# A change to a kernel

A Trainium2 kernel in raw Bass. Each change is traced through the code before it is run; then its result is given, and at the end why.

## The inputs

From the reference program:

~~~python
kernel_name = 'mk_conv_attn_hybrid_d2_conv_nhwc96_667c4a'
~~~

The reference program's inputs, by name, type and shape:

~~~text
x: float32 [8, 64, 64, 96]
L0_conv_in_proj_w: float32 [384, 96]
L0_conv_conv_w: float32 [192, 1, 3, 3]
L0_conv_conv_b: float32 [192]
L0_conv_x_proj_weight: float32 [4, 38, 192]
L0_conv_dt_projs_weight: float32 [4, 192, 6]
L0_conv_dt_projs_bias: float32 [4, 192]
L0_conv_A_logs: float32 [768, 16]
L0_conv_Ds: float32 [768]
L0_conv_ln_w: float32 [192]
L0_conv_ln_b: float32 [192]
L0_conv_out_proj_w: float32 [96, 192]
L1_attn_Wqkv: float32 [96, 288]
L1_attn_bqkv: float32 [288]
L1_attn_Wff: float32 [96, 96]
L1_attn_bff: float32 [96]
L1_ffn_W1: float32 [384, 96]
L1_ffn_b1: float32 [384]
L1_ffn_W2: float32 [96, 384]
L1_ffn_b2: float32 [96]
~~~

## The kernel

This version passes the check below. Parts that the changes do not touch are left out, as marked.

~~~python
from contextlib import ExitStack
import concourse.bass as bass
import numpy as np
# ... lines 4 to 9 stand in the diff
AX_X = mybir.AxisListType.X
P = 128
B, H, W, D = 8, 64, 64, 96
L = H * W
DI, NS, RANK, K = 192, 16, 6, 4
DLO, DHI = 128, DI - 128
T = 512
NCH = L // T
GD = P // NS
NBLK = DI // 32
# ... lines 20 to 22 left out
ROWS = T // W
TT = L // P
QT = T // P
WP = W + 2
FF = 4 * D
FM = FF // P
HEADS = 6
EPS_GN, EPS_LN = 1e-5, 1e-5
# ... lines 31 to 37 stand in the diff
    with ctx:
        def sb(name, shape, dt=F32):
            return ctx.enter_context(nc.sbuf_tensor(name, shape, dt))
        def sem(name):
            return ctx.enter_context(nc.semaphore(name))
        ident = sb("ident", [P, P])
        gmat = sb("gmat", [D, D])
        wconv = sb("wconv", [D, 9, 2 * P])
        wz = sb("wz", [D, DI])
# ... lines 47 to 49 left out
        dtb = sb("dtb", [P, 2, K])
        c30 = sb("c30", [P, 1])
        one = sb("one", [P, 1])
        eps5 = sb("eps5", [P, 1])
        negA = sb("negA", [P, K, NGRP])
        dsum = sb("dsum", [P, 2])
        dsk = sb("dsk", [P, 2, K])
# ... lines 57 to 63 stand in the diff
        wqkv = sb("wqkv", [D + 1, 3 * D])
        wqt = sb("wqt", [D, D + 1])
        wff = sb("wff", [D, D])
        bff = sb("bff", [P, D])
        hmask = sb("hmask", [D, D])
        w1q = sb("w1q", [D, FF], F8)
        w2q = sb("w2q", [P, FM, D], F8)
        b1q8 = sb("b1q8", [P, FM], F8)
# ... lines 72 to 84 stand in the diff
            return ps[:, i, :]
        class Carve:
            def __init__(self):
                self.at = 0
            def __call__(self, n, rows=P):
                v = arena[0:rows, self.at:self.at + n]
# ... lines 91 to 93 left out
        w_loaded, w_prep, w_fold, w_foldc = sem("w_loaded"), sem("w_prep"), sem("w_fold"), sem("w_foldc")
        w_act, passed = sem("w_act"), sem("passed")
        phase_done = sem("phase_done")
        x_loaded, xpose, xt_copied, gn_stat, gn_mean = sem("x_loaded"), sem("xpose"), sem("xt_copied"), sem("gn_stat"), sem("gn_mean")
        gn_v, gn_std, gn_nb, gn_nb2 = sem("gn_v"), sem("gn_std"), sem("gn_nb"), sem("gn_nb2")
# ... lines 99 to 107 stand in the diff
        e_v, e_v1, e_sqr, e_sd, e_xa, e_sm, e_smc = (sem("e_" + n) for n in ("v", "v1", "sqr", "sd", "xa", "sm", "smc"))
        e_tp, e_tc, e_at, e_x2 = (sem("e_" + n) for n in ("tp", "tc", "at", "x2"))
        f_tp, f_qx, f_h, f_y16, f_h16, f_qh, f_o, f_o16, f_s16, f_fin, stored = (
            sem("f_" + n) for n in ("tp", "qx", "h", "y16", "h16", "qh", "o", "o16", "s16", "fin", "stored"))
        block = ctx.enter_context(nc.Block())
        def wait_apart(eng, s, value):
            eng.wait_ge(s, value)
            eng.sem_inc(passed, 1)
# ... lines 116 to 127 stand in the diff
        w_dx = cvw(K * DI, RANK).rearrange("p (k d) -> p k d", d=DI)
        w_dt = cvw(K * DI, RANK).rearrange("p (k d) -> p k d", d=DI)
        w_1 = cvw(FF, D)
# ... lines 131 to 144 stand in the diff
        RDA, RH, RW = 3, 2, 4
        decay = [cv(2 * T).rearrange("p (a t) -> p a t", t=T) for _ in range(RDA)]
        hst = [cv(2 * T).rearrange("p (a t) -> p a t", t=T) for _ in range(RH)]
        wgt = [cv(2 * T).rearrange("p (a t) -> p a t", t=T) for _ in range(RW)]
        state = cv(NGRP)
        cv = Carve()
        cv(TT * D)
        x1 = cv(TT * D).rearrange("p (t d) -> p t d", d=D)
        dup_d, dup_a, dup_h = cv(DUPW), cv(DUPW), cv(DUPW)
        y_sh = cv(T, DHI)
        yv = [cv(T), cv(T, DHI)]
# ... lines 156 to 161 stand in the diff
        cv.at = TT * D
        cv(TT * D)
        cv(64)
        xa = cv(TT * (D + 1)).rearrange("p (t d) -> p t d", d=D + 1)
        cen = arena[:, 0:TT * D].rearrange("p (t d) -> p t d", d=D)
        sm = [cv(TT) for _ in range(4)]
# ... lines 168 to 184 left out
        def seq_rows(ap, r0):
            return ap.rearrange("p (w h) -> p h w", h=H)[:, bass.ds(r0, ROWS), :]
        STEPS = [(i, j) for i in range(4) for j in range(3)]
        SUMS = {}
        for i in range(4):
            SUMS.setdefault(3 * i + 5, []).append((3 * i, 3 * i + 1))
            SUMS.setdefault(3 * i + 6, []).append((3 * i + 2,))
# ... lines 192 to 203 stand in the diff
            def n(self, per, local):
                return self.b * (K * NCH * per) + (self.kk * NCH + self.c) * per + local
            def saved(self, local):
                return self.b * (K * (NCH - 1) * NSTEP) + self.kk * (NCH - 1) * NSTEP + local
        def chunks(eng, b, body, pre):
# ... lines 209 to 213 left out
            for kk in range(K):
                body(at(kk, 0, 0, kk == 0), at(kk, 1, 1), 0)
                with eng.Fori(0, (NCH - 2) // 2) as m:
                    body(at(kk, m * 2 + 1, 1), at(kk, m * 2 + 2, 0), 1)
                    body(at(kk, m * 2 + 2, 0), at(kk, m * 2 + 3, 1), 1)
# ... lines 219 to 225 stand in the diff
                     (xw_lo[:, :, 2 * P:], "xbc_lo"), (xw_hi[:, :, 2 * P:], "xbc_hi"),
                     (dtb[:].rearrange("p a k -> p (a k)"), "dtb"), (negA[:].rearrange("p k g -> p (k g)"), "alog"),
                     (dsk[:].rearrange("p a k -> p (a k)"), "dsk"), (cb, "cb"), (lnw, "lnw"), (lnb, "lnb"),
                     (wo[:, 0, :], "wo_lo"), (wo[0:DHI, 1, :], "wo_hi"), (wqkv, "wqkv"), (wqt, "wqt"), (wff, "wff"),
# ... lines 230 to 232 left out
            for dst, name in loads:
                sp.dma_start(dst if isinstance(dst, bass.AP) else dst[:, :], io[name]).then_inc(w_loaded, 16)
            sp.sem_inc(stored, 16)
            sp.drain().then_inc(phase_done, 1)
            sp.wait_ge(phase_done, ENGINES)
            def load_x(sp, b):
                for c in range(NCH):
                    sp.dma_start(xtok[:, c * QT:(c + 1) * QT, :], x_dram[bass.ds(b, 1), :, c * QT:(c + 1) * QT, :].rearrange("o p t d -> p (o t) d"))\
                        .then_inc(x_loaded, 16)
            with sp.Fori(0, nb) as b:
                load_x(sp, b)
                wait_apart(sp, x_loaded, (b * 2 + 1) * (16 * NCH))
                rendezvous(sp, b, 0)
                rendezvous(sp, b, 1)
# ... lines 247 to 264 stand in the diff
                wait_apart(sp, x_loaded, (b * 2 + 2) * (16 * NCH))
                rendezvous(sp, b, 3)
                with sp.Fori(0, NCH) as c:
                    sp.wait_ge(f_fin, b * NCH + c + 1)
                    sp.dma_start(out_dram[bass.ds(b, 1), :, bass.ds(c, 1), :, :].rearrange("o p c q d -> p (o c q) d"), fin)\
                        .then_inc(stored, 16)
                wait_apart(sp, stored, b * (16 * NCH) + 16 * NCH + 16)
# ... lines 272 to 278 stand in the diff
            pool.memset(eps5[:, :], EPS_GN).then_inc(w_prep, 1)
            pool.memset(xw_hi[:, :, 0:2 * P], 0.0).then_inc(w_prep, 1)
            pool.wait_ge(w_loaded, 16 * N_LOADS)
            for t in range(9):
                pool.tensor_tensor(wconv[:, t, 0:DLO], w_in[:, 0:DLO], w_cw[:, t, 0:DLO], ALU.mult).then_inc(w_prep, 1)
                for z in range(2):
                    pool.tensor_tensor(wconv[:, t, DLO + z * DHI:DLO + (z + 1) * DHI], w_in[:, DLO:DI], w_cw[:, t, DLO:DI],
                                       ALU.mult).then_inc(w_prep, 1)
# ... lines 287 to 307 stand in the diff
                        if s == 0:
                            pool.wait_ge(bc_copied, ch.n(2, 2))
                        if not (ch.first and s < RW):
                            pool.wait_ge(summed, ch.n(NSTEP, s - RW + 1))
# ... lines 312 to 321 stand in the diff
                    n = b * NCH + r
                    pool.wait_ge(d_aff, n * 2 + 2)
                    pool.wait_ge(d_sz, n * 2 + 2)
                    pool.tensor_tensor(yv[0], sqv[0], zv[0], ALU.mult).then_inc(d_g, 1)
                    pool.tensor_tensor(yv[1], sqv[1], zv[1], ALU.mult).then_inc(d_g, 1)
# ... lines 327 to 329 left out
        def _(act):
# ... lines 331 to 333 left out
            act.activation(negA[:], negA[:], ACT.Copy, scale=-1.0).then_inc(w_act, 1)
            act.activation(wz[:, :], w_in[:, DI:2 * DI], ACT.Copy).then_inc(w_act, 1)
            act.activation(nb30[:], dtb[:], ACT.Copy, scale=-1.0, bias=XCLAMP).then_inc(w_act, 1)
# ... lines 337 to 339 left out
            with act.Fori(0, nb) as b:
                for c in range(NCH):
                    act.wait_ge(xpose, b * NCH + c + 1)
                    act.activation(xT_img[:, ROWS * c + 1:ROWS * (c + 1) + 1, 1:W + 1],
                                   bank(c % 2)[0:D, :].rearrange("p (r w) -> p r w", w=W), ACT.Copy).then_inc(xt_copied, 1)
                act.wait_ge(gn_v, b * 5 + 5)
                act.activation(gsm[:, 3:4], gsm[:, 2:3], ACT.Sqrt).then_inc(gn_std, 1)
                act.wait_ge(gn_nb, b + 1)
                act.activation(xT_img[:, 1:H + 1, 1:W + 1], xT_img[:, 1:H + 1, 1:W + 1], ACT.Identity,
                               scale=gsm[:, 3:4], bias=gsm[:, 4:5]).then_inc(xt_copied, 1)
                rendezvous(act, b, 0)
                with act.Fori(0, NCH // 2) as r2:
                    for par in range(2):
# ... lines 353 to 355 left out
                        for z in range(2):
                            dst = dup_b[par][z][:, 0:ROWS * 2 * W].rearrange("p (r w) -> p r w", w=2 * W)
                            src = bank(2 * par + z).rearrange("p (r w) -> p r w", w=W)
                            for h in range(2):
                                act.activation(dst[:, :, h * W:(h + 1) * W], src, ACT.Silu, bias=cb[:, z:z + 1])\
                                    .then_inc(conv_silu, 1)
                rendezvous(act, b, 1)
                def clamp_exp(ch, z):
# ... lines 364 to 369 stand in the diff
                def square_log(ch, z):
# ... lines 371 to 376 stand in the diff
                        if z == 0:
                            act.wait_ge(drive_ready, ch.n(NGRP, -NGRP))
                        else:
# ... lines 380 to 388 stand in the diff
                    act.wait_ge(scan_done, ch.n(NGRP, 2 * s + 2))
                    col = 0 if ch.rev else T - 1
                    act.activation(state[:, 2 * s:2 * s + 2], hst[s % RH][:, :, col], ACT.Copy).then_inc(state_saved, 1)
                prev = {}
                def body(ch, nx, kind):
                    for s in range(NSTEP):
# ... lines 395 to 397 left out
                        for a in range(2):
                            act.activation(decay[s % RDA][:, a, :], bank(3 + a), ACT.Exp,
                                           scale=negA[:, ch.k, group(s, a):group(s, a) + 1]).then_inc(decay_ready, 1)
# ... lines 401 to 403 left out
                            if kind != 0:
                                p = Chunk(ch.b, ch.kk, ch.c - 1)
                                save_state(p, NSTEP - 1)
# ... lines 407 to 416 stand in the diff
                rendezvous(act, b, 2)
                with act.Fori(0, NCH) as r:
                    n = b * NCH + r
                    for dst, src in ((dup_d, y_d[:, :]), (dup_a, y_a), (dup_h, y_hi[:, :])):
                        d3 = dst[:, 0:ROWS * 2 * W].rearrange("p (r w) -> p r w", w=2 * W)
                        for h in range(2):
                            act.activation(d3[:, :, h * W:(h + 1) * W], seq_rows(src, r * ROWS), ACT.Copy).then_inc(d_dup, 1)
# ... lines 424 to 429 stand in the diff
                    act.wait_ge(d_cen, n * 2 + 2)
                    for z in range(2):
                        act.activation(sqv[z], yv[z], ACT.Square).then_inc(d_sq, 1)
                    act.wait_ge(d_var, n + 1)
                    act.activation(sd, bank(1), ACT.Sqrt, bias=eps5[:, :]).then_inc(d_std, 1)
                    act.wait_ge(d_yn, n * 2 + 2)
                    for z in range(2):
                        rr = P if z == 0 else DHI
                        act.activation(sqv[z], yv[z], ACT.Identity, scale=lnw[0:rr, z:z + 1], bias=lnb[0:rr, z:z + 1]).then_inc(d_aff, 1)
                    act.wait_ge(d_x1, n + 1)
                rendezvous(act, b, 3)
                for ln in range(2):
# ... lines 442 to 444 left out
                    act.activation(sm[1], sm[0], ACT.Sqrt, scale=1.0 / D, bias=eps5[:, :]).then_inc(e_sd, 1)
                    if ln == 0:
                        copies = [(g_sb, 0, D + 1, D + 1), (t1_sb, 1, D + 1, D), (kv_sb, 2, D, D), (n1_sb, 3, D, D), (m_sb, 4, D + 1, D)]
                        for i, (dst, bk, rows, cols) in enumerate(copies):
# ... lines 449 to 451 left out
                            act.activation(dst, bank(bk)[0:rows, 0:cols], ACT.Copy).then_inc(e_smc, 1)
                        with act.Fori(0, NCH) as c:
                            act.wait_ge(e_tp, b * NCH + c + 1)
                            act.activation(xaT, bank(5)[0:D + 1, :], ACT.Copy).then_inc(e_tc, 1)
                    else:
                        with act.Fori(0, NCH) as c:
                            n = b * NCH + c
                            wait_apart(act, f_tp, n + 1)
                            act.activation(qx, bank(0)[0:D, :], ACT.Copy, saturate=False).then_inc(f_qx, 1)
                            for m in range(FM):
                                act.wait_ge(f_h, n * FM + m + 1)
                                act.activation(y16[m], bank(1 + m), ACT.Copy).then_inc(f_y16, 1)
                            for m in range(FM):
                                act.wait_ge(f_y16, n * FM + m + 1)
                                act.activation(h16[m], y16[m], ACT.Relu, bias=b1q[:, m:m + 1]).then_inc(f_h16, 1)
                            act.wait_ge(f_o, n + 1)
                            act.activation(o16, bank(4)[:, 0:QT * D].rearrange("p (q d) -> p q d", d=D), ACT.Copy).then_inc(f_o16, 1)
                rendezvous(act, b, 4)
        @block.tensor
        def _(pe):
            pe.wait_ge(w_loaded, 16 * N_LOADS)
            for k in range(K):
                r0 = DHI * (k % 2)
                if k >= 2:
                    pe.wait_ge(w_foldc, 4 * (k - 1))
                pe.matmul(bank(2 * (k % 2))[:, 0:DI], w_dx[:, k, 0:DLO], w_dt[:, k, :], start=True, stop=True).then_inc(w_fold, 1)
# ... lines 478 to 481 left out
            with pe.Fori(0, nb) as b:
                pe.wait_ge(x_loaded, (b * 2 + 1) * (16 * NCH))
                for c in range(NCH):
                    if c >= 2:
                        pe.wait_ge(xt_copied, b * (NCH + 1) + c - 1)
                    for q in range(QT):
                        mm = pe.transpose(bank(c % 2)[0:D, q * P:(q + 1) * P], xtok[:, c * QT + q, :], ident[:, :])
                    mm.then_inc(xpose, 1)
                pe.wait_ge(gn_v, b * 5 + 2)
                pe.matmul(bank(2)[0:D, 0:2], gmat[:, :], gmv, start=True, stop=True).then_inc(gn_mean, 1)
                rendezvous(pe, b, 0)
                with pe.Fori(0, NCH // 2) as r2:
                    for par in range(2):
                        n = b * NCH + r2 * 2 + par
                        pe.wait_ge(conv_silu, n * 4 + 4)
                        for z in range(2):
                            for t in range(9):
                                dy, dx = t // 3, t % 3
                                mm = pe.matmul(bank(2 * par + z).rearrange("p (r w) -> p r w", w=W), wconv[:, t, z * P:(z + 1) * P],
                                               xT_img[:, bass.ds(r2 * (2 * ROWS) + (par * ROWS + dy), ROWS), dx:dx + W],
                                               start=(t == 0), stop=(t == 8))
                        mm.then_inc(conv_done, 1)
                rendezvous(pe, b, 1)
                def project(ch, z):
                    if z == 0 and not ch.first:
                        pe.wait_ge(bc_copied, ch.n(2, 0))
                    if z in (1, 2):
                        pe.wait_ge(m_done, ch.n(2, z))
                    if z == 3:
                        pe.wait_ge(bc_copied, ch.n(2, 1))
                    pe.matmul(bank(7), xw_lo[:, ch.k, z * P:(z + 1) * P], u_lo[:, ch.dir, bass.ds(ch.t0, T)], start=True, stop=False)
                    pe.matmul(bank(7), xw_hi[:, ch.k, z * P:(z + 1) * P], u_hi[:, bass.ds(ch.t0, T)], start=False, stop=True)\
                        .then_inc(pre_filled, 1)
# ... lines 515 to 517 left out
                def sum_states(ch, steps):
                    pe.wait_ge(weighted, ch.n(NSTEP, steps[-1] + 1))
                    for s in steps:
# ... lines 521 to 523 left out
                        for a in range(2):
                            blk = 2 * j + a
                            row = 32 * blk if blk < 4 else ch.r0 + 32 * (blk - 4)
                            mm = pe.matmul(bank(5 if blk < 4 else 6)[row:row + 32, :], gather[:, i, :], wgt[s % RW][:, a, :],
                                           start=(i == 0), stop=(i == 3))
                        mm.then_inc(summed, 1)
                def body(ch, nx, kind):
# ... lines 531 to 564 stand in the diff
                    pe.wait_ge(d_sq, n * 2 + 2)
                    pe.matmul(bank(1), avg[:, :], sqv[0], start=True, stop=False)
                    pe.matmul(bank(1), avg[0:DHI, :], sqv[1], start=False, stop=True).then_inc(d_var, 1)
                    pe.wait_ge(d_g, n * 2 + 2)
                    for q in range(QT):
                        pe.matmul(bank(4)[:, q * D:(q + 1) * D], yv[0][:, q * P:(q + 1) * P], wo[:, 0, :], start=True, stop=False)
                        mm = pe.matmul(bank(4)[:, q * D:(q + 1) * D], yv[1][:, q * P:(q + 1) * P], wo[0:DHI, 1, :], start=False, stop=True)
                    mm.then_inc(d_out, 1)
# ... lines 573 to 575 left out
                for t in range(TT):
                    mm = pe.matmul(bank(0)[0:D + 1, 0:D + 1], xa[:, t, :], xa[:, t, :], start=(t == 0), stop=(t == TT - 1))
                mm.then_inc(e_sm, 1)
# ... lines 579 to 586 left out
                for c in range(NCH):
# ... lines 588 to 590 left out
                    for q in range(QT):
                        mm = pe.transpose(bank(5)[0:D + 1, q * P:(q + 1) * P], xa[:, c * QT + q, :], ident[:, :])
                    mm.then_inc(e_tp, 1)
# ... lines 594 to 598 left out
                    for q in range(QT):
                        mm = pe.matmul(bank(6)[:, q * D:(q + 1) * D], xaT[:, q * P:(q + 1) * P], m_sb, start=True, stop=True)
                    mm.then_inc(e_at, 1)
                pe.wait_ge(e_xa, b * 3 + 3)
                for c in range(NCH):
                    n = b * NCH + c
                    for q in range(QT):
                        mm = pe.transpose(bank(0)[0:D, q * P:(q + 1) * P], xa[:, c * QT + q, 0:D], ident[:, :])
                    mm.then_inc(f_tp, 1)
# ... lines 608 to 616 stand in the diff
                                           start=(m == 0), stop=(m == FM - 1))
                    mm.then_inc(f_o, 1)
                rendezvous(pe, b, 4)
# ... lines 620 to 626 stand in the diff
                for bk, xw, r in ((2 * (k % 2), xw_lo, slice(0, P)), (2 * (k % 2) + 1, xw_hi, slice(r0, r0 + DHI))):
                    src = bank(bk)
# ... lines 629 to 639 stand in the diff
            dve.drain().then_inc(phase_done, 1)
            dve.wait_ge(phase_done, ENGINES)
            with dve.Fori(0, nb) as b:
                for c in range(NCH):
                    dve.wait_ge(xt_copied, b * (NCH + 1) + c + 1)
                    dve.bn_stats(gst[:, c, :], xT_img[:, ROWS * c + 1:ROWS * (c + 1) + 1, 1:W + 1]).then_inc(gn_stat, 1)
# ... lines 646 to 648 left out
                dve.scalar_tensor_tensor(gmv[:, 1:2], gmv[:, 0:1], gmv[:, 0:1], gmv[:, 1:2], ALU.mult, ALU.add).then_inc(gn_v, 1)
                dve.wait_ge(gn_mean, b + 1)
                dve.tensor_copy(gsm[:, 0:2], bank(2)[0:D, 0:2]).then_inc(gn_v, 1)
                dve.wait_ge(gn_v, b * 5 + 3)
                dve.scalar_tensor_tensor(gsm[:, 5:6], gsm[:, 0:1], gsm[:, 0:1], gsm[:, 1:2], ALU.mult, ALU.subtract).then_inc(gn_v, 1)
                dve.wait_ge(gn_v, b * 5 + 4)
                dve.tensor_scalar(gsm[:, 6:7], gsm[:, 5:6], -1.0, EPS_GN, ALU.mult, ALU.add).then_inc(gn_nb2, 1)
                dve.wait_ge(gn_nb2, b * 2 + 1)
                dve.reciprocal(gsm[:, 2:3], gsm[:, 6:7]).then_inc(gn_v, 1)
                dve.wait_ge(gn_std, b + 1)
                dve.tensor_scalar(gsm[:, 7:8], gsm[:, 0:1], -1.0, None, ALU.mult).then_inc(gn_nb2, 1)
                dve.wait_ge(gn_nb2, b * 2 + 2)
                dve.tensor_scalar(gsm[:, 4:5], gsm[:, 7:8], gsm[:, 3:4], None, ALU.mult).then_inc(gn_nb, 1)
                rendezvous(dve, b, 0)
                with dve.Fori(0, NCH // 2) as r2:
                    for par in range(2):
# ... lines 665 to 669 left out
                        anti = 2 * W - W - par * ROWS - r2 * (2 * ROWS)
                        dve.tensor_copy(seq_rows(u_lo[:, 0, :], h0), rotated(lo, full, 2 * W + 1, h0)).then_inc(u_placed, 1)
                        dve.tensor_copy(seq_rows(u_lo[:, 1, :], h0), rotated(lo, full, 2 * W - 1, anti)).then_inc(u_placed, 1)
                        dve.tensor_copy(seq_rows(u_hi[up, :], h0), rotated(hi, up, 2 * W + 1, h0)).then_inc(u_placed, 1)
                        dve.tensor_copy(seq_rows(u_hi[dn, :], h0), rotated(hi, dn, 2 * W - 1, anti)).then_inc(u_placed, 1)
# ... lines 675 to 693 stand in the diff
                    for z, (y, rows, bk, uu) in enumerate((((y_d[:, :], y_a)[ch.dir], slice(0, P), 5, u_lo[:, 0, :]),
                                                           (y_hi[:, :], r, 6, u_hi[:, :]))):
                        wait_apart(dve, summed, ch.n(NSTEP, NSTEP - 1 + z))
                        dst, src = y[rows, cols], bank(bk)[rows, :]
# ... lines 698 to 704 left out
                def body(ch, nx, kind):
                    flip = slice(None, None, -1) if ch.rev else slice(None)
                    for s in range(NSTEP):
# ... lines 708 to 710 left out
                        for a in range(2):
                            q = 2 * s + a
                            drive = bank(q % 3)
                            dve.tensor_tensor(drive, drive, b_rep[ch.par], ALU.mult).then_inc(drive_ready, 1)
# ... lines 715 to 726 left out
                            dve.tensor_tensor_scan(hst[s % RH][:, a, flip], decay[s % RDA][:, a, flip], drive[:, flip],
                                                   0.0 if kind == 0 else state[:, q:q + 1], ALU.mult, ALU.add).then_inc(scan_done, 1)
                        if s == 3 and not ch.first:
# ... lines 730 to 739 stand in the diff
                rendezvous(dve, b, 2)
                wait_apart(dve, x_loaded, (b * 2 + 2) * (16 * NCH))
                with dve.Fori(0, NCH) as r:
# ... lines 743 to 745 left out
                    dve.tensor_tensor(r3(yv[0]), rotated(dup_d, slice(0, P), 2 * W - 1, W - r * ROWS),
                                      rotated(dup_a, slice(0, P), 2 * W + 1, r * ROWS), ALU.add).then_inc(d_y, 1)
                    dve.wait_ge(d_shift, n + 1)
                    dve.tensor_tensor(r3(yv[1]), rotated(dup_h, slice(0, DHI), 2 * W - 1, W - r * ROWS), r3(y_sh), ALU.add).then_inc(d_y, 1)
                    dve.wait_ge(d_mean, n + 1)
                    dve.tensor_tensor(yv[0], yv[0], bank(0), ALU.subtract).then_inc(d_cen, 1)
                    dve.tensor_tensor(yv[1], yv[1], bank(0)[0:DHI, :], ALU.subtract).then_inc(d_cen, 1)
# ... lines 753 to 755 left out
                    dve.tensor_tensor(yv[0], yv[0], rs, ALU.mult).then_inc(d_yn, 1)
                    dve.tensor_tensor(yv[1], yv[1], rs[0:DHI, :], ALU.mult).then_inc(d_yn, 1)
                    dve.wait_ge(d_out, n + 1)
                    dve.tensor_tensor(x1[:, bass.ds(r * QT, QT), :], bank(4)[:, 0:QT * D].rearrange("p (q d) -> p q d", d=D),
                                      xtok[:, bass.ds(r * QT, QT), :], ALU.add).then_inc(d_x1, 1)
                rendezvous(dve, b, 3)
                wide = lambda v: v.unsqueeze(2).to_broadcast([P, TT, D])
                for ln in range(2):
# ... lines 764 to 766 left out
                    dve.tensor_reduce(sm[0], x1, AX_X, ALU.add).then_inc(e_v, 1)
                    dve.wait_ge(e_v, v0 + 1)
                    dve.tensor_scalar(sm[2], sm[0], 1.0 / D, None, ALU.mult).then_inc(e_v1, 1)
                    dve.wait_ge(e_v1, b * 2 + ln + 1)
                    dve.tensor_tensor(cen, x1, wide(sm[2]), ALU.subtract).then_inc(e_v, 1)
                    dve.wait_ge(e_sqr, b * 2 + ln + 1)
                    dve.tensor_reduce(sm[0], xa[:, :, 0:D], AX_X, ALU.add).then_inc(e_v, 1)
# ... lines 774 to 776 left out
                    dve.tensor_tensor(xa[:, :, 0:D], cen, wide(sm[3]), ALU.mult).then_inc(e_xa, 1)
                    if ln == 0:
                        dve.wait_ge(e_sm, b * 5 + 3)
                        dve.tensor_tensor(kv_sb, bank(2)[0:D, 0:D], hmask[:, :], ALU.mult).then_inc(e_smc, 1)
                        dve.wait_ge(e_sm, b * 5 + 5)
                        dve.tensor_copy(m_sb[0:D, :], bank(4)[0:D, 0:D])
                        dve.tensor_tensor(m_sb[D:D + 1, :], bank(4)[D:D + 1, 0:D], bff[D:D + 1, :], ALU.add).then_inc(e_smc, 1)
                        with dve.Fori(0, NCH) as c:
# ... lines 785 to 787 left out
                            dve.tensor_tensor(xc, bank(6)[:, 0:QT * D].rearrange("p (q d) -> p q d", d=D), xc, ALU.add).then_inc(e_x2, 1)
                        dve.wait_ge(e_x2, b * NCH + NCH)
                    else:
                        with dve.Fori(0, NCH) as c:
                            n = b * NCH + c
                            for m in range(FM):
                                wait_apart(dve, f_h16, n * FM + m + 1)
                                dve.tensor_copy(qh[m], h16[m], saturate=False).then_inc(f_qh, 1)
                            dve.wait_ge(f_o16, n + 1)
                            dve.tensor_tensor(s16, o16, b2q[:, :].unsqueeze(1).to_broadcast([P, QT, D]), ALU.add).then_inc(f_s16, 1)
                            dve.wait_ge(f_s16, n + 1)
                            dve.wait_ge(stored, n * 16 + 16)
                            dve.tensor_tensor(fin, s16, x1[:, bass.ds(c * QT, QT), :], ALU.add).then_inc(f_fin, 1)
                rendezvous(dve, b, 4)
def layouts(a):
# ... lines 803 to 805 left out
    def lo_hi(v):
        return np.stack([v[:DLO], np.concatenate([v[DLO:], v[DLO:]])], axis=1)
    bc = np.stack([np.concatenate([np.tile(xp[k, RANK:RANK + NS], (GD, 1)), np.tile(xp[k, RANK + NS:], (GD, 1))]).T
                   for k in range(K)], axis=1)
    bc_hi = np.zeros((P, K, 2 * P), f)
# ... lines 811 to 822 stand in the diff
    wqkv = np.concatenate([a["L1_attn_Wqkv"], a["L1_attn_bqkv"][None]])
    return {
        "x": a["x"].reshape(B, L, D),
        "ident": np.eye(P, dtype=f),
        "gmat": (grp[:, None] == grp[None]).astype(f) / f(D // 32),
        "spread": spread.reshape(P, -1), "gather": gather.reshape(P, -1),
        "hmask": (head[:, None] == head[None]).astype(f) * f((D // HEADS) ** -0.5),
        "w_in": win.T, "cw": np.tile(cw.reshape(DI, 9).T.reshape(1, -1), (D, 1)),
# ... lines 831 to 854 left out
~~~

## The check

Each version is built for the chip and then run in the instruction-level simulator with its race detector on. The run must end, and the outputs must be finite and agree with the reference within bounds. A version can fail by a data race, a semaphore race, a deadlock, NaN or inf, wrong values, a read of memory that it has not written, or a refusal by the build. The simulator fills memory that was never written with NaN and refuses most reads of bytes that still belong to an earlier tile.

## Change 1, to the kernel above

~~~diff
--- before.py
+++ after.py
@@ -4,6 +4,7 @@
 from concourse import mybir
 F32 = mybir.dt.float32
 F16 = mybir.dt.float16
+BF16 = mybir.dt.bfloat16
 F8 = mybir.dt.float8e5
 ALU = mybir.AluOpType
 ACT = mybir.ActivationFunctionType
@@ -31,7 +32,7 @@
 XCLAMP = 30.0
 NPH = 5
 N_LOADS = 27
-N_PREP = 6 + 27
+N_PREP = 5 + 27
 ENGINES = 5
 def build(nc, io, out, nb=B):
     ctx = ExitStack()
@@ -57,7 +58,7 @@
         cb = sb("cb", [P, 2])
         lnw = sb("lnw", [P, 2])
         lnb = sb("lnb", [P, 2])
-        spread = sb("spread", [P, 4, P])
+        spread = sb("spread", [3 * 32, 4, P], BF16)
         gather = sb("gather", [P, 4, 32])
         avg = sb("avg", [P, P])
         wo = sb("wo", [P, 2, D])
@@ -72,13 +73,13 @@
         b1q = sb("b1q", [P, FM])
         b2q8 = sb("b2q8", [P, D], F8)
         b2q = sb("b2q", [P, D])
-        xT = sb("xT", [D, WP * WP])
         u_lo = sb("u_lo", [P, 2, L])
         u_hi = sb("u_hi", [P, L])
         y_d = sb("y_d", [P, L])
         y_hi = sb("y_hi", [P, L])
         y_a = u_lo[:, 0, :]
-        ARENA = 19200
+        gsm = sb("gsm", [D, 8])
+        ARENA = 23552
         arena = sb("arena", [P, ARENA])
         ps = ctx.enter_context(nc.psum_tensor("ps", [P, 8, T], F32))
         def bank(i):
@@ -99,9 +100,12 @@
         conv_done, conv_silu, u_placed = sem("conv_done"), sem("conv_silu"), sem("u_placed")
         pre_filled, relu_done, e_done, sq_done, ln_done = sem("pre_filled"), sem("relu_done"), sem("e_done"), sem("sq_done"), sem("ln_done")
         t_done, m_done, delta_done, du_done, bc_copied = sem("t_done"), sem("m_done"), sem("delta_done"), sem("du_done"), sem("bc_copied")
-        p_loaded = sem("p_loaded")
+        mixed_done = sem("mixed_done")
+        split_rest, split_last, split_first = sem("split_rest"), sem("split_last"), sem("split_first")
+        packed_in = [sem("packed_delta"), sem("packed_du"), sem("packed_mixed")]
         bc_ready, decay_ready, drive_ready, scan_done = sem("bc_ready"), sem("decay_ready"), sem("drive_ready"), sem("scan_done")
         state_saved, weighted, summed, y_added = sem("state_saved"), sem("weighted"), sem("summed"), sem("y_added")
+        d_xt, d_xn = sem("d_xt"), sem("d_xn")
         d_dup, d_shift, d_y, d_mean, d_cen, d_sq, d_var = (sem("d_" + n) for n in ("dup", "shift", "y", "mean", "cen", "sq", "var"))
         d_std, d_rs, d_yn, d_aff, d_z, d_sz, d_g, d_out, d_x1 = (
             sem("d_" + n) for n in ("std", "rs", "yn", "aff", "z", "sz", "g", "out", "x1"))
@@ -116,12 +120,13 @@
         def rendezvous(eng, b, ph):
             eng.drain().then_inc(phase_done, 1)
             wait_apart(eng, phase_done, b * (NPH * ENGINES) + (ph + 2) * ENGINES)
-        xT_img = xT[:, :].rearrange("p (h w) -> p h w", w=WP)
         cv = Carve()
         xtok = cv(TT * D).rearrange("p (t d) -> p t d", d=D)
         gst = cv(NCH * 6, D).rearrange("p (c s) -> p c s", s=6)
         gmv = cv(2, D)
-        gsm = cv(8, D)
+        XT_AT = ARENA - WP * WP
+        xT = arena[0:D, XT_AT:ARENA]
+        xT_img = xT.rearrange("p (h w) -> p h w", w=WP)
         cvw = Carve()
         w_in = cvw(2 * DI, D)
         w_cw = cvw(9 * DI, D).rearrange("p (t d) -> p t d", d=DI)
@@ -131,14 +136,17 @@
         w_2 = cvw(FM * D).rearrange("p (m d) -> p m d", d=D)
         w_b1 = cvw(FM)
         w_b2 = cvw(D)
+        w_sp = cvw(4 * P, 3 * 32)
         DUPW = ROWS * 2 * W + 72
         cv = Carve()
         cv(TT * D)
         dup_b = [[cv(DUPW) for _ in range(2)] for _ in range(2)]
         cv = Carve()
-        dl = [cv(T), cv(T)]
-        du = [cv(T), cv(T)]
-        packed = [cv(3 * T).rearrange("p (j t) -> p j t", t=T) for _ in range(2)]
+        delta_lo, du_lo = cv(T), cv(T)
+        mixed = cv(T)
+        rest = cv(T)
+        parts = [cv(3 * T // 2).bitcast(BF16).rearrange("p (c t) -> p c t", t=T) for _ in range(3)]
+        packed = [[cv(NBLK * T // 2, 3 * 32).bitcast(BF16).rearrange("p (j t) -> p j t", t=T) for _ in range(2)] for _ in range(2)]
         b_rep = [cv(T) for _ in range(2)]
         c_rep = [cv(T) for _ in range(2)]
         t_e, t_q, t_l = cv(T), cv(T), cv(T)
@@ -156,6 +164,7 @@
         sqv = [cv(T), cv(T, DHI)]
         sd, rs = cv(T), cv(T)
         zv = [cv(T), cv(T, DHI)]
+        xn = cv(T, D)
         cv = Carve()
         xa = cv(TT * (D + 1)).rearrange("p (t d) -> p t d", d=D + 1)
         assert cv.at <= TT * D + TT
@@ -192,12 +201,15 @@
         def group(s, a):
             i, j = STEPS[s]
             return (2 * j + a) * 4 + i
+        def first_part(v):
+            return v.bitcast(BF16).rearrange("p (t h) -> p t h", h=2)[:, :, 1]
         class Chunk:
             def __init__(self, b, kk, c, first=False):
                 self.b, self.kk, self.c, self.first = b, kk, c, first
                 self.k = K_ORDER[kk]
                 self.rev, self.dir = self.k >= 2, self.k % 2
                 self.r0 = DHI * self.dir
+                self.d0 = DHI - self.r0
                 self.t0 = ((NCH - 1 - c) if self.rev else c) * T
                 self.par = None
                 self.early = isinstance(c, int) and kk == 0 and c < 2
@@ -219,7 +231,7 @@
                 body(at(kk, NCH - 1, 1), at(kk + 1, 0, 0) if kk + 1 < K else None, 2)
         @block.sync
         def _(sp):
-            loads = [(ident, "ident"), (gmat, "gmat"), (spread[:].rearrange("p i m -> p (i m)"), "spread"),
+            loads = [(ident, "ident"), (gmat, "gmat"), (w_sp, "spread"),
                      (gather[:].rearrange("p i m -> p (i m)"), "gather"), (hmask, "hmask"),
                      (w_in, "w_in"), (w_cw.rearrange("p t d -> p (t d)"), "cw"),
                      (w_dx.rearrange("p k d -> p (k d)"), "w_dx"), (w_dt.rearrange("p k d -> p (k d)"), "w_dt"),
@@ -247,18 +259,14 @@
                 def pre(ch):
                     if not ch.early:
                         wait_apart(sp, bc_ready, ch.n(NSTEP, -NSTEP))
-                    q = packed[ch.par]
-                    sp.wait_ge(delta_done, ch.n(2, 1))
-                    sp.dma_start(q[0:64, 0, :], dl[0][0:64, :]).then_inc(p_loaded, 16)
-                    sp.dma_start(q[0:64, 1, :], dl[0][64:128, :]).then_inc(p_loaded, 16)
-                    sp.wait_ge(du_done, ch.n(2, 1))
-                    sp.dma_start(q[64:128, 0, :], du[0][0:64, :]).then_inc(p_loaded, 16)
-                    sp.dma_start(q[64:128, 1, :], du[0][64:128, :]).then_inc(p_loaded, 16)
-                    sp.wait_ge(delta_done, ch.n(2, 2))
-                    r = slice(ch.r0, ch.r0 + DHI)
-                    sp.dma_start(q[0:64, 2, :], dl[1][r, :]).then_inc(p_loaded, 16)
-                    sp.wait_ge(du_done, ch.n(2, 2))
-                    sp.dma_start(q[64:128, 2, :], du[1][r, :]).then_inc(p_loaded, 16)
+                    to_delta, to_du = packed[ch.par]
+                    moves = ([(to_delta, blk, 32 * blk) for blk in range(4)], [(to_du, blk, 32 * blk) for blk in range(4)],
+                             [(to_delta, 4 + h, ch.d0 + 32 * h) for h in range(2)] + [(to_du, 4 + h, ch.r0 + 32 * h) for h in range(2)])
+                    for v in range(3):
+                        sp.wait_ge(split_last, ch.n(3, v + 1))
+                        sp.wait_ge(split_first, ch.n(6, 2 * v + 2))
+                        for to, blk, row in moves[v]:
+                            sp.dma_start(to[:, blk, :], parts[v][row:row + 32, :, :]).then_inc(packed_in[v], 16)
                 chunks(sp, b, lambda ch, nx, kind: pre(nx) if nx else None, pre)
                 rendezvous(sp, b, 2)
                 load_x(sp, b)
@@ -272,7 +280,6 @@
                 rendezvous(sp, b, 4)
         @block.gpsimd
         def _(pool):
-            pool.memset(xT[:, :], 0.0).then_inc(w_prep, 1)
             pool.memset(avg[:, :], 1.0 / DI).then_inc(w_prep, 1)
             pool.memset(c30[:, :], XCLAMP).then_inc(w_prep, 1)
             pool.memset(one[:, :], 1.0).then_inc(w_prep, 1)
@@ -287,21 +294,29 @@
             pool.drain().then_inc(phase_done, 1)
             pool.wait_ge(phase_done, ENGINES)
             with pool.Fori(0, nb) as b:
+                for edge in (xT_img[:, 0, :], xT_img[:, H + 1, :], xT_img[:, 1:H + 1, 0], xT_img[:, 1:H + 1, W + 1]):
+                    pool.memset(edge, 0.0)
                 rendezvous(pool, b, 0)
                 rendezvous(pool, b, 1)
                 def softplus_part(ch, z):
                     pool.wait_ge(sq_done, ch.n(2, z + 1))
-                    pool.tensor_tensor(t_q[:, :], t_e[:, :], t_q[:, :], ALU.subtract).then_inc(t_done, 1)
-                def times_u(ch, z):
-                    pool.wait_ge(delta_done, ch.n(2, z + 1))
+                    pool.tensor_tensor(t_q, t_e, t_q, ALU.subtract).then_inc(t_done, 1)
+                def times_u(ch):
+                    pool.wait_ge(delta_done, ch.n(2, 1))
                     if not ch.first:
-                        pool.wait_ge(p_loaded, ch.n(96, 0))
-                    uu = u_lo[:, ch.dir, bass.ds(ch.t0, T)] if z == 0 else u_hi[:, bass.ds(ch.t0, T)]
-                    pool.tensor_tensor(du[z][:, :], dl[z][:, :], uu, ALU.mult).then_inc(du_done, 1)
+                        pool.wait_ge(split_first, ch.n(6, -2))
+                    pool.tensor_tensor(du_lo, delta_lo, u_lo[:, ch.dir, bass.ds(ch.t0, T)], ALU.mult).then_inc(du_done, 1)
+                    pool.wait_ge(du_done, ch.n(1, 1))
+                    pool.wait_ge(split_first, ch.n(6, 2))
+                    pool.tensor_tensor(rest, du_lo, first_part(du_lo), ALU.subtract).then_inc(split_rest, 1)
+                    if not ch.first:
+                        pool.wait_ge(packed_in[1], ch.n(64, 0))
+                    pool.wait_ge(split_rest, ch.n(3, 2))
+                    pool.tensor_tensor(parts[1][:, 2, :], rest, first_part(rest), ALU.subtract).then_inc(split_last, 1)
                 def pre(ch):
-                    for z in range(2):
-                        softplus_part(ch, z)
-                        times_u(ch, z)
+                    softplus_part(ch, 0)
+                    times_u(ch)
+                    softplus_part(ch, 1)
                 def body(ch, nx, kind):
                     for s in range(NSTEP):
                         pool.wait_ge(scan_done, ch.n(NGRP, 2 * s + 2))
@@ -312,10 +327,10 @@
                         pool.tensor_tensor(wgt[s % RW], hst[s % RH], c_rep[ch.par].unsqueeze(1).to_broadcast([P, 2, T]),
                                            ALU.mult).then_inc(weighted, 1)
                         if nx:
-                            if s in (3, 7):
+                            if s in (3, 6):
                                 softplus_part(nx, s // 4)
-                            if s in (5, 9):
-                                times_u(nx, s // 6)
+                            if s == 5:
+                                times_u(nx)
                 chunks(pool, b, body, pre)
                 rendezvous(pool, b, 2)
                 with pool.Fori(0, NCH) as r:
@@ -364,6 +379,7 @@
                     act.wait_ge(pre_filled, ch.n(4, z + 1))
                     if not (ch.first and z == 0):
                         act.wait_ge(delta_done, ch.n(2, z))
+                        act.wait_ge(t_done, ch.n(2, z))
                     act.activation(t_e[:, :], bank(7)[:, :], ACT.Relu, scale=-1.0, bias=nb30[:, z, ch.k:ch.k + 1]).then_inc(relu_done, 1)
                     act.wait_ge(relu_done, ch.n(2, z + 1))
                     act.activation(t_e[:, :], t_e[:, :], ACT.Exp, scale=-1.0, bias=c30[:, :]).then_inc(e_done, 1)
@@ -371,6 +387,12 @@
                     act.wait_ge(e_done, ch.n(2, z + 1))
                     act.activation(t_q[:, :], t_e[:, :], ACT.Square, scale=0.5 ** 0.5).then_inc(sq_done, 1)
                     act.activation(t_l[:, :], t_e[:, :], ACT.Ln, bias=one[:, :]).then_inc(ln_done, 1)
+                def first_parts(ch, v):
+                    if not ch.first:
+                        act.wait_ge(packed_in[v], ch.n(64, 0))
+                    act.wait_ge(split_rest, ch.n(3, v + 1))
+                    act.activation(parts[v][:, 0, :], first_part((delta_lo, du_lo, mixed)[v]), ACT.Copy).then_inc(split_first, 1)
+                    act.activation(parts[v][:, 1, :], first_part(rest), ACT.Copy).then_inc(split_first, 1)
                 def copy_bc(ch, z):
                     act.wait_ge(pre_filled, ch.n(4, 3 + z))
                     if not ch.early:
@@ -380,9 +402,13 @@
                             act.wait_ge(weighted, ch.n(NSTEP, -NSTEP))
                     act.activation((b_rep, c_rep)[z][ch.par], bank(7), ACT.Copy).then_inc(bc_copied, 1)
                 def pre(ch):
-                    for z in range(2):
-                        clamp_exp(ch, z)
-                        square_log(ch, z)
+                    clamp_exp(ch, 0)
+                    square_log(ch, 0)
+                    first_parts(ch, 0)
+                    first_parts(ch, 1)
+                    clamp_exp(ch, 1)
+                    square_log(ch, 1)
+                    first_parts(ch, 2)
                     copy_bc(ch, 0)
                     copy_bc(ch, 1)
                 def save_state(ch, s):
@@ -407,10 +433,12 @@
                         elif kind != 2:
                             save_state(ch, s - 1)
                         if nx:
-                            if s in (2, 6):
+                            if s in (2, 5):
                                 clamp_exp(nx, s // 4)
-                            if s in (3, 7):
+                            if s in (3, 6):
                                 square_log(nx, s // 4)
+                            if s in (5, 7, 9):
+                                first_parts(nx, (s - 5) // 2)
                             if s == 10:
                                 copy_bc(nx, 0)
                 chunks(act, b, body, pre)
@@ -424,6 +452,8 @@
                     act.wait_ge(d_dup, n * 6 + 6)
                     act.activation(y_sh.rearrange("p (r w) -> p r w", w=W),
                                    rotated(dup_h, slice(DHI, P), 2 * W + 1, r * ROWS), ACT.Copy).then_inc(d_shift, 1)
+                    act.wait_ge(d_xt, n + 1)
+                    act.activation(xn, bank(5)[0:D, :], ACT.Identity, scale=gsm[:, 3:4], bias=gsm[:, 4:5]).then_inc(d_xn, 1)
                     act.wait_ge(d_z, n * 2 + 2)
                     for z in range(2):
                         act.activation(zv[z], bank(2 + z) if z == 0 else bank(3)[0:DHI, :], ACT.Silu).then_inc(d_sz, 1)
@@ -531,34 +561,39 @@
                     if not ch.first:
                         kk, c = (ch.kk, ch.c - 1) if kind else (ch.kk - 1, NCH - 1)
                         before = Chunk(ch.b, kk, c, kk == 0 and isinstance(c, int) and c == 0)
-                    pe.wait_ge(p_loaded, ch.n(96, 96))
+                    for v in range(3):
+                        pe.wait_ge(packed_in[v], ch.n(64, 64))
                     for s in range(NSTEP):
                         i, j = STEPS[s]
                         if not (ch.first and s == 0):
                             pe.wait_ge(decay_ready, ch.n(NGRP, 2 * s))
                             pe.wait_ge(scan_done, ch.n(NGRP, 2 * s - 1))
-                        q = packed[ch.par]
-                        for n, (row, bk) in enumerate(((0, 3), (32, 4), (64, (2 * s) % 3), (96, (2 * s + 1) % 3))):
-                            mm = pe.matmul(bank(bk), spread[row:row + 32, i, :], q[row:row + 32, j, :], start=True, stop=True)
+                        for a in range(2):
+                            for bk, q in ((3 + a, packed[ch.par][0]), ((2 * s + a) % 3, packed[ch.par][1])):
+                                mm = pe.matmul(bank(bk), spread[:, i, :], q[:, 2 * j + a, :], start=True, stop=True)
                         mm.then_inc(bc_ready, 1)
                         for steps in SUMS.get(s, []):
                             sum_states(ch, steps)
                         if not ch.first:
                             for steps in SUMS.get(s + NSTEP, []):
                                 sum_states(before, steps)
-                        if nx and s in (1, 5, 9, 11):
-                            project(nx, {1: 0, 5: 1, 9: 2, 11: 3}[s])
+                        if nx and s in (1, 4, 9, 11):
+                            project(nx, {1: 0, 4: 1, 9: 2, 11: 3}[s])
                     if nx is None:
                         for s in range(NSTEP, 2 * NSTEP):
                             for steps in SUMS.get(s, []):
                                 sum_states(ch, steps)
                 chunks(pe, b, body, pre)
                 rendezvous(pe, b, 2)
-                with pe.Fori(0, NCH) as r:
+                wait_apart(pe, x_loaded, (b * 2 + 2) * (16 * NCH))
+                for r in range(NCH):
                     n = b * NCH + r
-                    rhs = xT_img[:, bass.ds(r * ROWS + 1, ROWS), 1:W + 1]
-                    pe.matmul(bank(2).rearrange("p (r w) -> p r w", w=W), wz[:, 0:DLO], rhs, start=True, stop=True).then_inc(d_z, 1)
-                    pe.matmul(bank(3)[0:DHI, :].rearrange("p (r w) -> p r w", w=W), wz[:, DLO:DI], rhs, start=True, stop=True).then_inc(d_z, 1)
+                    for q in range(QT):
+                        mm = pe.transpose(bank(5)[0:D, q * P:(q + 1) * P], xtok[:, r * QT + q, :], ident[:, :])
+                    mm.then_inc(d_xt, 1)
+                    pe.wait_ge(d_xn, n + 1)
+                    pe.matmul(bank(2), wz[:, 0:DLO], xn, start=True, stop=True).then_inc(d_z, 1)
+                    pe.matmul(bank(3)[0:DHI, :], wz[:, DLO:DI], xn, start=True, stop=True).then_inc(d_z, 1)
                     pe.wait_ge(d_y, n * 2 + 2)
                     pe.matmul(bank(0), avg[:, :], yv[0], start=True, stop=False)
                     pe.matmul(bank(0), avg[0:DHI, :], yv[1], start=False, stop=True).then_inc(d_mean, 1)
@@ -608,9 +643,9 @@
                     wait_apart(pe, f_qx, n + 1)
                     for m in range(FM):
                         pe.matmul(bank(1 + m), w1q[:, m * P:(m + 1) * P], qx, start=True, stop=True).then_inc(f_h, 1)
-                    wait_apart(pe, f_qh, n * FM + FM)
                     if c:
                         pe.wait_ge(f_o16, n)
+                    wait_apart(pe, f_qh, n * FM + FM)
                     for q in range(QT):
                         for m in range(FM):
                             mm = pe.matmul(bank(4)[:, q * D:(q + 1) * D], qh[m][:, q * P:(q + 1) * P], w2q[:, m, :],
@@ -620,7 +655,7 @@
         @block.vector
         def _(dve):
             dve.wait_ge(w_loaded, 16 * N_LOADS)
-            dve.wait_ge(w_prep, 6)
+            dve.wait_ge(w_prep, 5)
             for k in range(K):
                 r0 = DHI * (k % 2)
                 dve.wait_ge(w_fold, 2 * k + 2)
@@ -629,11 +664,12 @@
                     dve.tensor_copy(xw[r, k, 0:DI], src[r, 0:DI]).then_inc(w_foldc, 1)
                     dve.tensor_copy(xw[r, k, DI:2 * P], src[r, DLO:DI]).then_inc(w_foldc, 1)
             dve.tensor_reduce(dsum[:, :], dsk[:], AX_X, ALU.add).then_inc(w_foldc, 1)
+            dve.tensor_copy(spread[:].rearrange("p i m -> p (i m)"), w_sp).then_inc(w_foldc, 1)
             dve.tensor_copy(w1q[:, :], w_1, saturate=False).then_inc(w_foldc, 1)
             dve.tensor_copy(w2q[:], w_2, saturate=False).then_inc(w_foldc, 1)
             dve.tensor_copy(b1q8[:, :], w_b1, saturate=False).then_inc(w_foldc, 1)
             dve.tensor_copy(b2q8[:, :], w_b2, saturate=False).then_inc(w_foldc, 1)
-            dve.wait_ge(w_foldc, 4 * K + 5)
+            dve.wait_ge(w_foldc, 4 * K + 6)
             dve.tensor_copy(b1q[:, :], b1q8[:, :]).then_inc(w_foldc, 1)
             dve.tensor_copy(b2q[:, :], b2q8[:, :]).then_inc(w_foldc, 1)
             dve.sem_inc(u_placed, 8)
@@ -675,19 +711,40 @@
                 rendezvous(dve, b, 1)
                 def at_least_log(ch, z):
                     dve.wait_ge(ln_done, ch.n(2, z + 1))
-                    dve.scalar_tensor_tensor(t_l[:, :], bank(7)[:, :], dtb[:, z, ch.k:ch.k + 1], t_l[:, :], ALU.add, ALU.max)\
-                        .then_inc(m_done, 1)
+                    dve.scalar_tensor_tensor(t_l, bank(7), dtb[:, z, ch.k:ch.k + 1], t_l, ALU.add, ALU.max).then_inc(m_done, 1)
                 def make_delta(ch, z):
                     dve.wait_ge(m_done, ch.n(2, z + 1))
                     dve.wait_ge(t_done, ch.n(2, z + 1))
                     if not ch.first:
-                        dve.wait_ge(p_loaded, ch.n(96, 0))
-                        dve.wait_ge(du_done, ch.n(2, 0))
-                    dve.tensor_tensor(dl[z][:, :], t_q[:, :], t_l[:, :], ALU.max).then_inc(delta_done, 1)
+                        dve.wait_ge(split_first, ch.n(6, 0))
+                        if z == 0:
+                            dve.wait_ge(du_done, ch.n(1, 0))
+                    dve.tensor_tensor((delta_lo, mixed)[z], t_q, t_l, ALU.max).then_inc(delta_done, 1)
+                    if z == 1:
+                        dve.wait_ge(delta_done, ch.n(2, 2))
+                        r = slice(ch.r0, ch.r0 + DHI)
+                        dve.tensor_tensor(mixed[r, :], mixed[r, :], u_hi[r, bass.ds(ch.t0, T)], ALU.mult).then_inc(mixed_done, 1)
+                def split(ch, v):
+                    if v == 0:
+                        dve.wait_ge(delta_done, ch.n(2, 1))
+                    else:
+                        dve.wait_ge(mixed_done, ch.n(1, 1))
+                    tile = (delta_lo, None, mixed)[v]
+                    if not (ch.first and v == 0):
+                        dve.wait_ge(split_first, ch.n(6, 2 * v))
+                        dve.wait_ge(split_last, ch.n(3, v))
+                    dve.tensor_tensor(rest, tile, first_part(tile), ALU.subtract).then_inc(split_rest, 1)
+                    if not ch.first:
+                        dve.wait_ge(packed_in[v], ch.n(64, 0))
+                    dve.wait_ge(split_rest, ch.n(3, v + 1))
+                    dve.tensor_tensor(parts[v][:, 2, :], rest, first_part(rest), ALU.subtract).then_inc(split_last, 1)
                 def pre(ch):
-                    for z in range(2):
-                        at_least_log(ch, z)
-                        make_delta(ch, z)
+                    at_least_log(ch, 0)
+                    make_delta(ch, 0)
+                    split(ch, 0)
+                    at_least_log(ch, 1)
+                    make_delta(ch, 1)
+                    split(ch, 2)
                 def add_y(ch):
                     cols = bass.ds(ch.t0, T)
                     r = slice(ch.r0, ch.r0 + DHI)
@@ -730,10 +787,12 @@
                             kk, c = (ch.kk, ch.c - 1) if kind else (ch.kk - 1, NCH - 1)
                             add_y(Chunk(ch.b, kk, c))
                         if nx:
-                            if s in (3, 7):
+                            if s in (3, 6):
                                 at_least_log(nx, s // 4)
+                            if s in (4, 7):
+                                make_delta(nx, s // 7)
                             if s in (4, 8):
-                                make_delta(nx, s // 8)
+                                split(nx, (s - 4) // 2)
                     if nx is None:
                         add_y(ch)
                 chunks(dve, b, body, pre)
@@ -811,12 +870,11 @@
     for k in range(K):
         r0 = DHI * (k % 2)
         bc_hi[r0:r0 + DHI, k] = bc[DLO:, k]
-    spread = np.zeros((P, 4, P), f)
+    spread = np.zeros((3 * 32, 4, P), f)
     gather = np.zeros((P, 4, 32), f)
     for i in range(4):
         for d in range(GD):
-            for blk in range(4):
-                spread[32 * blk + GD * i + d, i, d * NS:(d + 1) * NS] = 1
+            spread[3 * (GD * i + d):3 * (GD * i + d + 1), i, d * NS:(d + 1) * NS] = 1
             gather[d * NS:(d + 1) * NS, i, GD * i + d] = 1
     grp = np.arange(D) // (D // 32)
     head = np.arange(D) // (D // HEADS)
~~~

### Trace

**Step 1. The hunks in order.**
- A `BF16` name is added, and `N_PREP` goes from 33 to 32.
- `spread` becomes `[96, 4, P]` bf16. The `xT` tensor goes, `gsm` becomes its own tensor, and `ARENA` is 23552.
- `p_loaded` is replaced by `split_rest`, `split_last`, `split_first`, `mixed_done` and three `packed_in`. `d_xt` and `d_xn` are added.
- `xT` moves to the arena tail; `w_sp` is carved; `delta_lo`, `du_lo`, `mixed`, `rest`, `parts`, `packed` and `xn` are carved.
- `first_part` and `d0` are added. SP loads `w_sp` and issues 4 DMAs for each of 3 parts.
- Pool drops one memset, zeroes the image edges per batch, and `times_u` now splits `du_lo`.
- Act gains a `t_done` wait, `first_parts` and the `xn` activation. PE uses two bf16 matmuls per `a`, transposes x again, and swaps two waits.
- DVE copies `spread`, makes `mixed`, and gains `split`. The host `spread` is re-laid.

**Step 2. Setup counts.** Pool memsets left before the 27 products: avg, c30, one, eps5, xw_hi = 5, so 5 + 27 and `w_prep` 5 agree. On `w_foldc`, 16 fold copies, dsum, spread, w1q, w2q, b1q8 and b2q8 give 4K + 6. `w_sp` ends at float 4931 of the arena and is filled by a load before the `w_loaded` wait. These agree.

**Step 3. Space and aliasing.** The arena grows by 17408 bytes and `xT` gives back 17424; `spread` halves, and `gsm` adds 32. The total falls. Scan carve: 2048 through `rest`, 4352 through `parts`, 10496 through `packed`, 14080 through `t_l`, 17152 through `decay`, 19200 through `hst`, 23296 through `wgt`, then `state` (24 columns) to 23320. `xT` begins at 23552 - 4356 = 19196, so `wgt` overwrites it. Does anyone read the image after the scan? Phase 3 now builds `xn` from `xtok`, and the next batch re-zeroes the edges and rewrites the interior. The memsets lack increments, but `eng.drain().then_inc(phase_done, 1)` in rendezvous 0 covers them before the convolution. The four edges do not overlap the interior. Closed.

**Step 4. The `xn` path.** PE writes bank 5, Act waits `d_xt` n+1, and PE waits `d_xn` n+1 before its two matmuls and before the next transpose into bank 5. Act's next write of `xn` follows its own `d_z` wait. Banks 2 and 3 are rewritten only after `d_g`, which follows `d_sz`. `xtok` is covered by PE's new `x_loaded` wait. `gsm` survives because it left the arena. This path is ordered.

**Step 5. The bf16 split as arithmetic.** Element 1 of each pair is the high half, so `first_part` truncates to 8 significant bits. `rest` holds 16 bits; its own high half holds 8 and the remainder 8, so three parts rebuild the value. The DMA turns `[32, 3, T]` into 96 rows in the order 3·row + part, which matches `spread[3 * (GD * i + d):...]`. The hi projection writes both halves of bank 7, so rows `d0` keep delta while rows `r0` become delta·u. Values are right.

**Step 6. DMA counts and slots.** Each `packed_in[v]` gets 4·16 = 64 a chunk, and PE waits `ch.n(64, 64)`. Can a later chunk's DMAs fill an earlier count? `parts[v]` is rewritten only after `packed_in[v]` reaches `ch.n(64, 0)`, and SP sends only after that write, so no. The slot `packed[par]` is guarded by `bc_ready` of two chunks before.

**Step 7. Who touches `rest`.** It is one tile with three users per chunk. For v = 0, DVE writes it (`split_rest` 3n+1), Act reads it in `parts[0][:, 1, :]` (`split_first` 6n+2), and DVE reads it in `parts[0][:, 2, :]` (`split_last` 3n+1). For v = 1, Pool writes it. DVE's v = 2 asks for both readers: `split_first` 6n+4 and `split_last` 3n+2. Pool's write asks only:
`pool.wait_ge(du_done, ch.n(1, 1))`
`pool.wait_ge(split_first, ch.n(6, 2))`
No `split_last` 3n+1 appears. Does something else order DVE's second read ahead of Pool's write?

**Step 8. The steady body.** Pool calls `times_u(nx)` at s = 5, after waiting `scan_done` for `2 * s + 2` = 12. DVE runs `split(nx, 0)` at the end of s = 4, and the scans of s = 5 come later on its queue. The Trainium skill gives VectorE a strict FIFO queue, so that count implies the split's read is over. In the body the missing wait is covered.

**Step 9. The first chunk, in `pre`.** No scan runs yet. With n = 0:
- DVE: `make_delta(ch, 0)` sets `delta_done` to 1. `split(ch, 0)` writes `rest`, setting `split_rest` to 1, waits for that 1, then reads `rest` into `parts[0][:, 2, :]`, setting `split_last` to 1.
- Act: at `split_rest` 1 it runs two copies, setting `split_first` to 2.
- Pool: at `delta_done` 1 it writes `du_lo`; at `du_done` 1 and `split_first` 2 it writes `rest`.

Pool's inputs are `delta_done` (before the split), its own `du_done`, and Act's `split_first`, which descends from `split_rest`. None descends from DVE's second subtraction. If DVE is late, Pool overwrites `rest` under it. The engines are independent processors that meet only at semaphores, as the Trainium skill's architecture page says. In likely timing DVE ends first, since Act needs two activations, but that is no order. The lines that call `pre` are left out, yet each `pre` printed is passed to `chunks`, and `first` only removes waits that do not bear on this pair.

**Step 10. The semaphore beside it.** `split_last` is bumped by DVE for v = 0 and Pool for v = 1. In `pre` these two are unordered as well, so SP's wait for 3n+1 could be met by Pool's increment. That increment comes after Pool's write of `rest` and a second subtraction, so it is met later than the overlap.

**Step 11. Remaining places.** Act's `t_done` wait protects `t_e` from Pool's read. `delta_lo` is rewritten after `split_first` 6n and `du_done` n; `mixed` after `split_first` 6n. For progress: Pool at s = 5 needs Act's s = 5 `first_parts`, which needs PE's projection at s = 4 and DVE's s = 3 `m_done`; none needs Pool beyond s = 5. Act at s = 7 needs Pool's s = 5, and DVE's `split` at s = 8 needs Act's s = 7. No cycle appears. The swap of `f_o16` and `f_qh` keeps both waits ahead of the matmul.

**Step 12. Weighing.** Arithmetic, space, slots and progress hold. The one gap is Pool's write of `rest` in the first chunk's `pre` against DVE's read of `rest` for `parts[0][:, 2, :]`. It exists on every run as an unordered pair, and precedes the `split_last` ambiguity. The forecast is that the race detector reports a data race on `rest`.

Verdict before the run: it fails with a data race (chance of passing: 14 in 100).

### Result

The version failed with a data race.

~~~text
RaceCondition: Single-core race (core 0)
WRITE(arena) without proper synchronization with prior op READ(arena) which is DVE instruction #76, but this WRITE is only synchronized with DVE instructions through #75.
Prior Instruction I-11037 : DVE TensorTensor wait:S[split_rest]>=R[DVE_tmp_11034] out=[dt.bfloat16@arena_set+5120:[[47104, 128], [1, 512]]] in=[dt.float32@arena_set+1536:[[23552, 128], [1, 512]], dt.bfloat16@arena_set+3073:[[47104, 128], [2, 512]]] op=AluOpType.subtract  update:S[split_last]++1
Current Instruction I-973 :  PL TensorTensor wait:S[split_first]>=R[Pool_tmp_970] out=[dt.float32@arena_set+1536:[[23552, 128], [1, 512]]] in=[dt.float32@arena_set+512:[[23552, 128], [1, 512]], dt.bfloat16@arena_set+1025:[[47104, 128], [2, 512]]] op=AluOpType.subtract  update:S[split_rest]++1
~~~

## Trying a fix

Step 9 found this fault: DVE I-11037 is the second subtraction of `split(ch, 0)`, reading `rest` at offset 1536, and Pool I-973 is the write of `rest` in `times_u`. The write needs `split_last` at `ch.n(3, 1)`, which DVE's #76 supplies.

~~~diff
--- before.py
+++ after.py
@@ -309,4 +309,5 @@
                     pool.wait_ge(du_done, ch.n(1, 1))
                     pool.wait_ge(split_first, ch.n(6, 2))
+                    pool.wait_ge(split_last, ch.n(3, 1))
                     pool.tensor_tensor(rest, du_lo, first_part(du_lo), ALU.subtract).then_inc(split_rest, 1)
                     if not ch.first:
~~~

The wait puts Pool's write of `rest` behind DVE's read, and fixes the order of the `split_last` increments: DVE, Pool, DVE. DVE's first split needs nothing from Pool's later work in that chunk, and in the body it precedes the scans Pool already awaits, so no cycle forms. No space or count changes. The remaining risk is a second fault hidden behind the first, in the unprinted lines or the bf16 path; a pass is likely. Chance of passing: 85 in 100.

The patched version passed the check.

The run confirms that the added wait clears the reported race and hides no second fault in the simulator; the patched version was not run on a chip. It cures the fault, because it waits for the reading instruction's own increment. The only overlap given up is the unsafe one between DVE's read and Pool's write. In the steady body the `scan_done` wait already implied this order. No other printed place needs mending.

## Why change 1 failed

The rule comes from the Trainium skill's architecture page: engines run in parallel, and only semaphores order them. A writer must therefore be ordered after every reader of the old contents, by its own wait or through another order that implies it. Before the change Pool wrote `du` and DVE wrote `dl`, so neither tile had both engines as writers. `p_loaded` guarded the reuse of both against the DMAs, and `du_done` guarded `dl` against Pool's read. A chip could be harmed, since a late DVE would compute delta's third part from du's remainder (not run).

The trace in hindsight. The forecast was right. Steps 7 to 9 decided it, naming both instructions and the missing `split_last` at 3n+1. The message does not name the chunk; that it falls in the first `pre` stays likely, and the calls to `pre` are in left-out lines.

Step 7 is false in "Pool's write asks only" two waits: `times_u` also waits for `delta_done` at 2n+1 and, after the first chunk, for `split_first` at 6n-2. Step 9 supplies the first, and neither orders the read.

Step 10's second fault, `split_last` raised by two unordered engines, is absent from the patched version: Pool now waits for DVE's increment before raising its own. The passing run also bears out, in the simulator, the space, count and progress checks of steps 2 to 6 and 11.

To carry over. When a change makes one scratch buffer serve several engines in turn, check that each new writer is ordered, directly or through other waits, after every reader of the previous contents, and check the prologue separately, where the main loop's incidental waits are absent.
